# A change to a kernel

A Trainium2 kernel in raw Bass. Each change is traced through the code before it is run; then its result is given, and at the end why.

## The inputs

The reference program's inputs, by name, type and shape:

~~~text
x: float32 [6250, 128]
src: int32 [206250]
dst: int32 [206250]
edge_weight: float32 [206250]
L0_gnn_W: float32 [128, 128]
L0_gnn_W_gate: float32 [128, 1]
L0_gnn_b_gate: float32 [1]
L1_gnn_W: float32 [128, 128]
L1_gnn_b: float32 [128]
L2_gnn_W_msg: float32 [256, 128]
L2_gnn_b_msg: float32 [128]
L2_gnn_W_upd: float32 [256, 128]
L2_gnn_b_upd: float32 [128]
L3_gnn_hyperedge_weight: float32 [6250]
L3_gnn_W: float32 [128, 128]
L3_gnn_b: float32 [128]
L3_gnn_gamma: float32 [128]
L3_gnn_beta: float32 [128]
~~~

## The kernel

This version passes the check below. Parts that the changes do not touch are left out, as marked.

~~~python
from contextlib import ExitStack
import concourse.bass as bass
import numpy as np
from concourse import mybir
from concourse.bass import IndirectOffsetOnAxis
F32, I32, BF16, F16 = mybir.dt.float32, mybir.dt.int32, mybir.dt.bfloat16, mybir.dt.float16
ALU = mybir.AluOpType
ACT = mybir.ActivationFunctionType
AX = mybir.AxisListType
P = 128
NODES, EDGES = 6250, 206250
TILES = -(-NODES // P)
LAST = NODES - (TILES - 1) * P
WD = 2
WCOLS = WD * TILES
GROUPS = 25
WINDOWS = GROUPS * P
HOT = 8
TILE_HOTS = P // WD // HOT
HALF = HOT // 2
PAIRS = HOT // 2
WEIGHTS = 2
HOT_SLOTS = 3
ALIGN = 16
SAMPLES = 102
RUN = ALIGN * SAMPLES
ROWS = P * SAMPLES
BLOCKS = P // ALIGN
FILLED = EDGES // RUN
NO_NODE = 16384
FITS = P // ALIGN - 1
LOW = 2048.0
TOGETHER = 4
WIDE = P + 2
CHUNKS = -(-EDGES // P)
PADDED = CHUNKS * P
BATCH = 5
BATCHES = -(-GROUPS // BATCH)
LOT_BANKS = (3, 6, 7)
THREE = -(-TILES // 3)
PARTS = 2 * P + 2
EPS = 1e-5
SLOTS = 6
LAP = 2 * SLOTS
W_UP, H_UP = 256.0, 64.0
W_MAX, W0_MAX = 2.0, 4.0
SET = 7
FOURS = -(-TILES // 4)
HALVES = 2 * TILE_HOTS
FULL = TILES + TILES % 2
PARTED = FULL + WEIGHTS * TILES
FIRST = 6
HALF_TILES = (range(0, 4 * FIRST), range(4 * FIRST, TILES))
HOMES = (((0, 1), (2, 3)), ((4, 5), (0, 2)), ((1, 3), (4, 0)), ((5, 2), (1, 4)), ((3, 0), (5, 1)), ((2, 4), (3, 5)))
KEYS = 2 * P
GROUP_WORDS = KEYS + WEIGHTS * P
SET_COLS = HALF * WD
ESIZE = {F32: 4, I32: 4, BF16: 2, F16: 2}
def row(t, j):
    if isinstance(j, int):
        return t[:, j]
    return t[:, bass.ds(j, 1)].rearrange("p a f -> p (a f)")
def slab(t, j):
    if isinstance(j, int):
        return t[j]
    return t[bass.ds(j, 1)].rearrange("a p n -> (a p) n")
def on(j, lag=0):
    return not isinstance(j, int) or 0 <= j - lag < TILES
def later(j, n):
    return not isinstance(j, int) or j >= n
def fours_at(c, h):
    if c % 2:
        return range(h - 1, h) if 1 <= h <= FIRST else range(0)
    return range(FIRST + h, FIRST + h + 1) if FIRST + h < FOURS else range(0)
def pair_of(k, c):
    return k * (SLOTS // 2) + c // 2
def home(c, half):
    return HOMES[c // 2 % len(HOMES)][c % 2][half]
def load_at(ph, c):
    return (ph - 1) * TILES + c
def sum_bank(ph, j, c):
    return j if ph == 1 and isinstance(j, int) and j < TOGETHER else c % 2
def pair_at(c):
    return (c // 2 + 2) % (SLOTS // 2)
def tiles_loop(eng, body, lag):
    peel = LAP + 1
    for j in range(peel):
        body(j, 0, j)
    with eng.Fori(0, (TILES - peel) // LAP) as k:
        for u in range(LAP):
            body(k * LAP + (peel + u), k * (LAP // SLOTS), peel + u)
    for j in range(TILES, TILES + lag):
        body(j, 0, j)
def lot_tiles(n):
    return slice(4 * n, min(4 * n + 4, TILES))
def batch(m):
    return range(m * BATCH, min(m * BATCH + BATCH, GROUPS))
def hot_at(c, h):
    return (c * TILE_HOTS + h) % HOT_SLOTS
def unit_at(c, u):
    return (c + u) % 3
def before_at(b, c, u):
    return (b, c, u - 2) if u >= 2 else (1 - b, c - 1, u + HALVES - 2)
class Chain:
    def __init__(self, eng, sem, start=0):
        self.eng, self.sem, self.start, self.n = eng, sem, start, 0
    def __call__(self, ins):
        self.n += 1
        ins.then_inc(self.sem, 1)
        self.eng.wait_ge(self.sem, self.start + self.n)
    def mark(self, ins):
        self.n += 1
        ins.then_inc(self.sem, 1)
        return self.start + self.n
    def wait(self, n):
        self.eng.wait_ge(self.sem, n)
def gnn_kernel(nc, x, src, dst, edge_weight, w0, wg0, bg0, w1, b1, wm, bm, wu, bu, hyper, w3, b3, gamma, beta, out):
    ctx = ExitStack()
    with ctx:
        sems = {}
        def s(name):
            if name not in sems:
                sems[name] = ctx.enter_context(nc.semaphore(name))
            return sems[name]
        place = [16512]
        def at(name, shape, dt, offset):
            size = int(np.prod(shape[1:])) * ESIZE[dt]
            return nc.alloc_sbuf_tensor_at(name, shape, dt, offset=offset), offset + -(-size // 32) * 32
        def keep(name, shape, dt):
            t, place[0] = at(name, shape, dt, place[0])
            return t
        src_pad = nc.dram_tensor("src_pad", (PADDED,), I32).ap()
        dst_pad = nc.dram_tensor("dst_pad", (PADDED,), I32).ap()
        w_pad = nc.dram_tensor("w_pad", (PADDED,), I32).ap()
        table = nc.dram_tensor("edge_table", (ROWS, 3 * ALIGN), I32).ap()
        groups = nc.dram_tensor("edge_groups", (GROUPS + 1, P, GROUP_WORDS), F16).ap()
        by_source = nc.dram_tensor("counts_by_source", (FULL // 2, P, TILES, 2, P), F16).ap()
        g_dram = nc.dram_tensor("gated_parts", (TILES, P, 2 * P), F16).ap()
        X = keep("X", [P, TILES, P], F32)
        ident = keep("ident", [P, P], F32)
        minus16 = keep("minus16", [P, P], F16)
        w0g = keep("w0g", [P, P + 1], F32)
        w1t = keep("w1t", [P, P], F32)
        w3s = keep("w3s", [P, P], F32)
        w_h = keep("w_h", [P, 2, P], F32)
        w_s = keep("w_s", [P, P], F32)
        b1s = keep("b1s", [P, P], F32)
        bus = keep("bus", [P, P], F32)
        bmu = keep("bmu", [P, P], F32)
        cols = keep("cols", [P, 8], F32)
        stats = keep("stats", [P, TILES, 6], F32)
        rstd = keep("rstd", [P, TILES], F32)
        nmr = keep("nmr", [P, TILES], F32)
        extra = keep("extra", [P, TILES, 2], F32)
        indeg = keep("indeg", [P, TILES], F32)
        binv = keep("binv", [P, TILES], F32)
        hyp = keep("hyp", [P, TILES], F32)
        t49 = keep("t49", [P, 3, TILES], F32)
        small = keep("small", [P, SLOTS, 8], F32)
        flag = keep("flag", [P, 1], I32)
# ... lines 161 to 168 left out
        stage, o = at("stage", [P, 2, PARTED, P], F16, o)
        wt_at = o
        wt, o = at("wt", [P, 6, WEIGHTS, len(HALF_TILES[1]), P], F16, o)
# ... lines 172 to 178 left out
        rec, _ = at("rec", [P, GROUPS, BLOCKS, 3, ALIGN], I32, o)
# ... lines 180 to 184 left out
        before, r = at("before", [P, P], F32, r)
        ones, r = at("ones", [P, P], F32, r)
        diff, r = at("diff", [P, P], I32, r)
# ... lines 188 to 200 left out
        viol, _ = at("viol", [P, RUN], BF16, o)
# ... lines 202 to 209 left out
        first, o = at("first", [P, GROUPS], I32, o)
# ... lines 211 to 215 left out
        h_dram = nc.dram_tensor("gathered_rows", (TILES * P, WIDE), F32).ap()
        Ha, o = at("Ha", [P, TILES, PARTS], F16, base0)
        Hb, o = at("Hb", [P, TILES, PARTS], F16, o)
        a_turned, _ = at("a_turned", [P, SLOTS // 2, TILES, 2, P], F16, o)
# ... lines 220 to 245 left out
        OT, _ = at("OT", [P, TILES, P], F32, base0)
        ybig, _ = at("ybig", [P, 3, 4, P], F32, o2 - 2 * SET * P * 4)
        ps = ctx.enter_context(nc.psum_tensor("ps", [P, 8, 512], F32))
        def a_slot(ph, c, i):
            if ph == 4:
                return a_turned[:, pair_at(c), i, c % 2]
            return a_tiles[:, load_at(ph, c) % SLOTS, i]
        def two_tiles(j):
            cols = by_source.rearrange("i p j a d -> p i j (a d)")
            return cols[:, :, j] if isinstance(j, int) else cols[:, :, bass.ds(j, 1)].rearrange("p i j n -> p i (j n)")
        def vec(ap):
            return ap.rearrange("(a b) -> a b", a=1)
        def spread(ap, n):
            return bass.AP(ap.tensor, 0, [[0, P], [1, n]])
        block = ctx.enter_context(nc.Block())
        def branch(eng, layers):
            eng.wait_ge(s("flag"), 1)
            found = eng.value_load(flag[0:1, 0:1], min_val=0, max_val=8 * P)
            with eng.If(found == 0):
                layers(False)
            with eng.Else():
                layers(True)
        def counts_stored(eng):
            eng.wait_ge(s("stored0"), 16 * 25)
            eng.wait_ge(s("stored1"), 16 * 24)
        @block.sync
        def _(sp):
            def run_in(to, of, over, done, nth):
                tail = P - P // 4
                sp.dma_start(to[0:tail, 0:RUN + over], bass.AP(of.tensor, 0, [[RUN, tail], [1, RUN + over]])).then_inc(s(done), 16)
                sp.wait_ge(s("run_pads"), nth)
                sp.dma_start(to[tail:FILLED, 0:RUN + over], bass.AP(of.tensor, tail * RUN, [[RUN, FILLED - tail], [1, RUN + over]])).then_inc(s(done), 16)
                sp.dma_start(to[FILLED:FILLED + 1, 0:EDGES - FILLED * RUN], vec(of[FILLED * RUN:EDGES])).then_inc(s(done), 16)
            run_in(dst_run, dst, 1, "dst_in", 1)
            run_in(w_run, edge_weight, 0, "w_in", 2)
# ... lines 281 to 287 left out
            def store_groups(m):
                lot = batch(m)
                sp.wait_ge(s("meta_w"), m + 1)
                sp.wait_ge(s("keys_in"), 16 * (m + 1))
                to = groups[lot.start:lot.stop].rearrange("n e x -> e n x")
                sp.dma_start(to[:, :, 0:KEYS], keys_b[:, m % 2]).then_inc(s("meta_stored"), 16)
                sp.dma_start(to[:, :, KEYS:], weights_b[:, m % 2]).then_inc(s("meta_stored"), 16)
            def turn_keys(m):
                sp.wait_ge(s("pre"), m + 1)
                if m >= 2:
                    sp.wait_ge(s("meta_stored"), 32 * (m - 1))
                sp.dma_start_transpose(keys_b[:, m % 2].rearrange("e n (a x) -> e (n a) x", a=2),
                                       pre[:].rearrange("q n a e -> q (n a e)")).then_inc(s("keys_in"), 16)
                if m:
                    store_groups(m - 1)
                sp.dma_start_transpose(turned_w[:].rearrange("e a (n q) -> e (a n) q", q=P),
                                       pre_w[:].rearrange("q a n e -> q (a n e)")).then_inc(s("weights_turned"), 16)
            def store_gated(c):
                sp.wait_ge(s("g_parts"), c + 1)
                tiles = slice(c * SET, (c + 1) * SET)
                sp.dma_start(g_dram[tiles].rearrange("i p n -> p i n"), G[:, tiles].rearrange("p i a f -> p i (a f)")).then_inc(s("g_stored"), 16)
            for m in range(3):
                turn_keys(m)
            sp.wait_ge(s("meta_stored"), 32)
            for n in range(2):
                sp.dma_start(meta[:, n], groups[n]).then_inc(s(f"meta_in{n}"), 16)
# ... lines 314 to 321 left out
            spare = (BATCHES - 1) % 2
            sp.dma_start(groups[GROUPS, :, 0:KEYS], keys_b[:, spare, 0]).then_inc(s("meta_stored"), 16)
            sp.dma_start(groups[GROUPS, :, KEYS:], weights_b[:, spare, 0]).then_inc(s("meta_stored"), 16)
            store_gated(SET - 1)
            def layers(general):
                if general:
# ... lines 328 to 337 left out
                    return
                sp.wait_ge(s("g_stored"), 16 * SET)
                sp.wait_ge(s("meta_stored"), 32 * (BATCHES + 1))
                def hand_on(j, k, c):
                    b, pair = c % 2, pair_of(k, c)
                    if b:
                        sp.wait_ge(s("hot_ready"), j * TILE_HOTS + TILE_HOTS)
                        to = (c // 2 + 2) % 2
                        of = groups[pair + 2] if isinstance(j, int) else groups[bass.ds(pair + 2, 1)].rearrange("a e x -> (a e) x")
                        sp.dma_start(meta[:, to], of).then_inc(s(f"meta_in{to}"), 16)
                    if b and later(j, 2):
                        sp.wait_ge(s("four_done"), (pair - 1) * FOURS + FIRST)
                    elif later(j, 4):
                        sp.wait_ge(s("four_done"), (pair - 1) * FOURS)
                    def turn(a, done, turned):
                        part = slice(a * P, (a + 1) * P)
                        sp.wait_ge(s(done), (j + 1) * HALVES)
                        sp.dma_start(g_in[:, c % 4, part], slab(g_dram, j)[:, part]).then_inc(s(f"g_loaded{b}"), 16)
                        for half, tiles in enumerate(HALF_TILES):
                            first = FULL + a * TILES + tiles.start
                            sp.dma_start_transpose(wt[:, home(c, half), a, 0:len(tiles)],
                                                   stage[:, b, first:first + len(tiles)].rearrange("p i d -> p (i d)")).then_inc(s(turned), 16)
                    turn(0, "hi_done", f"hi_turned{b}")
                    sp.dma_start(two_tiles(j), stage[:, b, 0:FULL].rearrange("p (i a) d -> p i (a d)", a=2)).then_inc(s(f"stored{b}"), 16)
                    turn(1, "lo_done", f"lo_turned{b}")
                tiles_loop(sp, hand_on, 0)
                def load_counts(ph, j, c):
                    q = load_at(ph, c) % SLOTS
                    sp.dma_start(a_tiles[:, q].rearrange("p (i a) d -> p i (a d)", a=2), two_tiles(j)).then_inc(s(f"a_in{q}"), 16)
                sp.wait_ge(s("stored1"), 16 * (TILES // 2))
                sp.wait_ge(s("stored0"), 16 * (TILES // 2))
                sp.wait_ge(s("lo_turned1"), 32 * (TILES // 2))
                sp.wait_ge(s("hi_turned1"), 32 * (TILES // 2))
                for j in (1, 2):
                    load_counts(1, j, j)
                counts_stored(sp)
                sp.wait_ge(s("lo_turned0"), 32 * GROUPS)
                sp.wait_ge(s("hi_turned0"), 32 * GROUPS)
                load_counts(1, 0, 0)
                sp.wait_ge(s("added"), FOURS * GROUPS)
                for j in (3, 4, 5):
                    load_counts(1, j, j)
                for ph in (1, 2, 3, 4):
                    def step(j, k, c, ph=ph):
                        if not on(j) or (ph == 1 and not later(j, SLOTS)):
                            return
                        if ph < 4:
                            if later(j, SLOTS):
                                sp.wait_ge(s(f"sum_done{ph}"), j - (SLOTS - 1))
                            elif ph > 1:
                                sp.wait_ge(s(f"sum_done{ph - 1}"), TILES - SLOTS + 1 + c)
                            load_counts(ph, j, c)
                        elif c % 2 == 0:
                            if later(j, SLOTS):
                                sp.wait_ge(s("sum_done4"), j - (SLOTS - 2))
# ... lines 393 to 398 left out
            def general_sum(ph):
                sp.wait_ge(s("g_rows_all"), ph + 1)
                sp.dma_start(h_dram.rearrange("(i p) f -> p i f", p=P), rows_all[:]).then_inc(s("g_table"), 16)
                with sp.Fori(0, CHUNKS) as c:
                    sp.wait_ge(s("g_free"), c + (ph * (CHUNKS + 1) + 1))
                    for a, b in enumerate((src_pad, dst_pad, w_pad)):
                        sp.dma_start(edge_in[:, a:a + 1], b[bass.ds(c * P, P)].rearrange("(a b) -> a b", b=1)).then_inc(s("g_in"), 16)
            branch(sp, layers)
            for n in range(FOURS - 1):
                sp.wait_ge(s("x_out"), n + 1)
                sp.dma_start(out[n * 4 * P:(n + 1) * 4 * P].rearrange("(i p) f -> p i f", p=P), X[:, lot_tiles(n), :]).then_inc(s("out_stored"), 16)
            sp.wait_ge(s("x_out"), FOURS)
            sp.dma_start(out[(TILES - 1) * P:NODES], X[0:LAST, TILES - 1, :]).then_inc(s("out_stored"), 16)
            sp.wait_ge(s("out_stored"), 16 * FOURS)
        @block.gpsimd
        def _(pool):
            g = nc.gpsimd
            g.iota(io_b[:], pattern=[[1, P], [0, 2]], base=0, channel_multiplier=0, allow_small_or_imprecise_dtypes=True).then_inc(s("iotas"), 1)
            g.iota(diff[:], pattern=[[1, P]], base=0, channel_multiplier=-1).then_inc(s("iotas"), 1)
            g.iota(basei[:], pattern=[[-TILES * WD * P, GROUPS]], base=0, channel_multiplier=-TILES * WD).then_inc(s("iotas"), 1)
            g.memset(X[:, TILES - 1, :], 0.0).then_inc(s("x_zero"), 1)
# ... lines 420 to 428 left out
            for n in range(GROUPS):
                g.indirect_dma_start(out=rec[:, n].rearrange("p k a b -> p (k a b)"), out_offset=None, in_=table,
                                     in_offset=IndirectOffsetOnAxis(ap=first[:, n:n + 1], axis=0)).then_inc(s(f"rec_in{n // BATCH}"), 16)
            def interleave(m):
                pool.wait_ge(s("weights_turned"), 16 * (m + 1))
                if m >= 2:
                    pool.wait_ge(s("meta_stored"), 32 * (m - 1))
                to = weights_b[:, m % 2].rearrange("p n (q a b) -> p a n q b", q=P // 2, b=2)
                for a in range(WEIGHTS):
                    last = g.tensor_copy(to[:, a], turned_w[:, a].rearrange("p (n q b) -> p n q b", n=BATCH, b=2))
                last.then_inc(s("meta_w"), 1)
            def high_parts(c):
                pool.wait_ge(s("h0_done"), (c + 1) * SET)
                g.tensor_copy(G[:, c * SET:(c + 1) * SET, 0], H0[:, c * SET:(c + 1) * SET]).then_inc(s("g_high"), 1)
            interleave(0)
            interleave(1)
# ... lines 445 to 454 left out
            def layers(general):
                if not general:
                    return
                pool.wait_ge(s("keys_in"), 16 * BATCHES)
                g.iota(gio[:], pattern=[[1, P]], base=0, channel_multiplier=0, allow_small_or_imprecise_dtypes=True)
                g.iota(shift[:], pattern=[[-P, TILES]], base=0, channel_multiplier=0, allow_small_or_imprecise_dtypes=True).then_inc(s("g_iotas"), 1)
# ... lines 461 to 469 left out
        def _(pe):
            mm, tr = nc.tensor.matmul, nc.tensor.transpose
            pe.wait_ge(s("hot_samples"), 1)
            for f in range(SAMPLES):
                last = mm(ps[:, 2, 0:GROUPS], hot_b[:, f // 2, :, f % 2], hot_g[:, f // 2, :, f % 2], start=f == 0, stop=f == SAMPLES - 1)
            last.then_inc(s("hist_ps"), 1)
            pe.wait_ge(s("weights_in"), 16 * 17)
            pe.wait_ge(s("consts"), 1)
            tr(ps[:, 0, 0:P], wraw[:, 0], ident[:])
            tr(ps[:, 0, P:2 * P], wraw[:, 1], ident[:])
            tr(ps[:, 0, 3 * P:4 * P], hrows[:], ident[:])
            tr(ps[:, 0, 2 * P:3 * P], wraw[:, 2], ident[:]).then_inc(s("w_ps"), 1)
            pe.wait_ge(s("hist"), 1)
            mm(ps[:, 3, 0:GROUPS], before[:], hist[:], start=True, stop=True)
# ... lines 484 to 488 left out
            for j in range(TILES + 1):
                if j < TILES:
                    pe.wait_ge(s("h0_row"), j + 1)
                    if j >= 2:
                        pe.wait_ge(s("h0_copied"), j - 1)
                    tr(ps[:, 4 + j % 2, 0:P], hs0[:, j % SLOTS], ident[:]).then_inc(s("h0_turned"), 1)
                if j >= 1:
                    t, lot = j - 1, (j - 1) // 3
# ... lines 497 to 503 left out
            def general_sum(ph):
                with pe.Fori(0, CHUNKS) as c:
                    with pe.Fori(0, TILES) as j:
                        pe.wait_ge(s("g_hot"), (c + ph * CHUNKS) * TILES + j + 1)
                        mm(ps[:, 0, 0:WIDE], one_hot[:], picked[:], start=True, stop=True).then_inc(s("g_mm"), 1)
            def layers(general):
                def sum_four(n, cp, g, both=True):
                    f, e = n * FOURS + g, (cp + g) % 2
                    if not (isinstance(n, int) and n * FOURS + g < 2):
                        pe.wait_ge(s("added"), f - 1)
                    half = int(g >= FIRST)
                    for i in range(4 * g, min(4 * g + 4, TILES)):
                        o = ps[:, 6 + e, (i % 4) * P:(i % 4 + 1) * P]
                        for b in range(1 + both):
                            c = 2 * cp + b
                            at_ = wt[:, home(c, half), :, i - HALF_TILES[half].start]
                            mm(o, at_[:, 0], g_in[:, c % 4, 0:P], start=i % 4 == 0 and b == 0, stop=False, skip_group_check=True)
                            mm(o, at_[:, 0], g_in[:, c % 4, P:2 * P], start=False, stop=False, skip_group_check=True)
                            last = mm(o, at_[:, 1], g_in[:, c % 4, 0:P], start=False, stop=True, skip_group_check=True)
                    last.then_inc(s("four_done"), 1)
                def take_high(b, c, u):
                    o = ps[:, 2 * unit_at(c, u) + 1, 0:HALF * WCOLS].rearrange("p (i x) -> p i x", i=TILES)
                    mm(o, minus16[:], stage[:, b, FULL:FULL + TILES, u * SET_COLS:(u + 1) * SET_COLS], start=False, stop=True, skip_group_check=True).then_inc(s("low_left"), 1)
                def half_windows(j, b, c, u):
                    n = j * HALVES + u
                    if later(j, 1) or u >= 2:
                        pe.wait_ge(s("hi_done"), n - 1)
                        take_high(*before_at(b, c, u))
                    if later(j, 1) or u >= 3:
                        pe.wait_ge(s("lo_done"), n - 2)
                    h, bank = hot_at(c, u // 2), 2 * unit_at(c, u)
                    for v in range(HALF):
                        win = (u % 2) * HALF + v
                        into = lambda k: ps[:, bank + k, 0:HALF * WCOLS].rearrange("p (i x) -> p i x", i=TILES)[:, :, v * WD:(v + 1) * WD]
                        rows_ = hot_r[:, h, win // 2, :, win % 2]
                        codes = lambda a: hot_c[:, h, win // 2, a, :, win % 2].rearrange("p (i d) -> p i d", i=TILES)
                        mm(into(0), rows_, codes(0), start=v == 0, stop=True, skip_group_check=True)
                        mm(into(1), rows_, codes(1), start=v == 0, stop=False, skip_group_check=True)
                        last = mm(into(1), rows_, codes(2), start=False, stop=True, skip_group_check=True)
                    last.then_inc(s("unit_done"), 1)
                def loaded(n, b):
                    pe.wait_ge(s(f"hi_turned{b}"), (n + 1) * 32)
                    pe.wait_ge(s(f"lo_turned{b}"), (n + 1) * 32)
                    pe.wait_ge(s(f"g_loaded{b}"), (n + 1) * 32)
                def build(j, k, c):
                    back = 1 + (c % 2 == 0)
                    n, cp = pair_of(k, c) - back, c // 2 - back
                    for h in range(TILE_HOTS):
                        pe.wait_ge(s("hot_ready"), j * TILE_HOTS + (h + 1))
                        half_windows(j, c % 2, c, 2 * h)
                        half_windows(j, c % 2, c, 2 * h + 1)
                        for g in fours_at(c, h):
                            if not isinstance(n, int) or n >= 0:
                                if g == 0:
                                    loaded(n, 0)
                                    loaded(n, 1)
                                sum_four(n, cp, g)
                if general:
                    general_sum(0)
                else:
                    tiles_loop(pe, build, 0)
                    for u in (HALVES - 2, HALVES - 1):
                        pe.wait_ge(s("hi_done"), (TILES - 1) * HALVES + u + 1)
                        take_high(0, TILES - 1, u)
                    for n in (GROUPS - 2, GROUPS - 1):
                        for b in range(1 + (n < GROUPS - 1)):
                            loaded(n, b)
                        for g in range(FOURS):
                            sum_four(n, n, g, n < GROUPS - 1)
                for ph in (1, 2, 3, 4):
                    moving = Hb if ph % 2 == 0 else Ha
                    def first_tiles():
                        for part in range(SET):
                            pe.wait_ge(s("h_ready1"), part + 1)
                            for j in (1, 2, 0, 3):
                                if part == 0:
                                    pe.wait_ge(s(f"a_in{load_at(1, j) % SLOTS}"), (load_at(1, j) // SLOTS + 1) * 16)
                                for i in range(part * SET, (part + 1) * SET):
                                    last = mm(ps[:, sum_bank(1, j, j), 0:PARTS], a_slot(1, j, i), Ha[:, i], start=i == 0, stop=i == TILES - 1, skip_group_check=True)
                                if part == SET - 1 and j == 3:
                                    last.then_inc(s("sum_done1"), TOGETHER)
                    def step(j, k, c, ph=ph, moving=moving):
                        q = c % SLOTS
                        if ph == 1 and not general and isinstance(j, int) and j < TOGETHER:
                            if j == 0:
                                first_tiles()
                        elif on(j) and not general:
# ... lines 591 to 597 left out
                            for i in range(TILES):
                                last = mm(ps[:, sum_bank(ph, j, c), 0:PARTS], a_slot(ph, c, i), moving[:, i], start=i == 0, stop=i == TILES - 1)
                            last.then_inc(s(f"sum_done{ph}"), 1)
                        if ph != 3 and on(j, 1):
                            t, d = j - 1, c - 1
# ... lines 603 to 605 left out
                            if ph == 2:
                                pe.wait_ge(s("hrow_ready"), t + 1)
                                tr(ps[:, 4 + d % 2, P:2 * P], hrow[:, d % SLOTS], ident[:])
                            tr(ps[:, 4 + d % 2, 0:P], agg[:, d % SLOTS], ident[:]).then_inc(s(f"t_done{ph}"), 1)
                        if ph != 3 and on(j, 2):
                            t, d = j - 2, c - 2
# ... lines 612 to 620 left out
                            else:
                                last = mm(o[:, 0:P], w3s[:], aggt[:, d % SLOTS, 0], start=True, stop=True)
                            last.then_inc(s(f"mm_done{ph}"), 1)
                    if general:
                        general_sum(ph)
# ... lines 626 to 631 left out
            for n in range(FOURS):
                pe.wait_ge(s("y_ready"), n + 1)
                if n >= 4:
                    pe.wait_ge(s("x_out"), n - 3)
                tiles = lot_tiles(n)
                for i in range(tiles.stop - tiles.start):
                    last = tr(ps[:, 4 + n % 4, i * P:(i + 1) * P], ybig[:, n % 3, i], ident[:])
                last.then_inc(s("y_turned"), 1)
        @block.vector
        def _(dve):
            v = nc.vector
            tail = P - P // 4
            v.memset(dst_run[tail:P], NO_NODE).then_inc(s("run_pads"), 1)
            v.memset(w_run[tail:P], 0.0).then_inc(s("run_pads"), 1)
            v.memset(src_run[tail:P], 0).then_inc(s("run_pads"), 1)
            dve.wait_ge(s("iotas"), 3)
            v.tensor_scalar(ident[:], diff[:], 0, None, ALU.is_equal)
            v.tensor_scalar(minus16[:], diff[:], 0, -1.0, ALU.is_equal, ALU.mult)
            v.tensor_scalar(before[:], diff[:], 0, None, ALU.is_gt)
            v.tensor_copy(basef[:], basei[:])
            v.memset(ones[:], 1.0).then_inc(s("consts"), 1)
            dve.wait_ge(s("consts"), 1)
            ch = Chain(dve, s("dve"))
            dve.wait_ge(s("dst_in"), 48)
            runs = dst_run[:, 0:RUN].rearrange("p (n a) -> p n a", a=ALIGN)[:, :, 0]
            v.tensor_scalar(smp[:, 0], runs, 1, P - 1, ALU.logical_shift_right, ALU.bitwise_and)
            ch(v.tensor_scalar(smp[:, 1], runs, 8, None, ALU.logical_shift_right))
            ch(v.tensor_copy(smpf[:], smp[:]))
            sample = lambda a, n: smpf[:, a].rearrange("p (f b) -> p f b", b=2).unsqueeze(2).to_broadcast([P, SAMPLES // 2, n, 2])
            v.tensor_tensor(hot_g[:], io_b[:, 0:GROUPS].unsqueeze(1).to_broadcast([P, SAMPLES // 2, GROUPS, 2]), sample(1, GROUPS), ALU.is_equal)
            v.tensor_tensor(hot_b[:], io_b[:].unsqueeze(1).to_broadcast([P, SAMPLES // 2, P, 2]), sample(0, P), ALU.is_equal).then_inc(s("hot_samples"), 1)
            blocks = lambda t: t.rearrange("p (n b) -> p n b", b=ALIGN)
            v.tensor_copy(tab[:, :, 1], blocks(dst_run[:, 0:RUN]))
            dve.wait_ge(s("w_in"), 48)
            v.tensor_copy(tab[:, :, 2].bitcast(F32), blocks(w_run[:])).then_inc(s("tab_keys"), 1)
            def norm(ph):
                c = Chain(dve, s("norm"), ph * 3)
                half = lambda a: stats[:, :, a]
                v.tensor_tensor(t49[:, 0], half(1), half(4), ALU.add)
                v.tensor_tensor(t49[:, 1], half(1), half(4), ALU.subtract)
                c(v.tensor_tensor(t49[:, 2], half(2), half(5), ALU.add))
                v.tensor_tensor(t49[:, 1], t49[:, 1], t49[:, 1], ALU.mult)
                c(v.tensor_scalar(t49[:, 2], t49[:, 2], 1.0 / P, EPS, ALU.mult, ALU.add))
                v.scalar_tensor_tensor(t49[:, 1], t49[:, 1], 0.25, t49[:, 2], ALU.mult, ALU.add).then_inc(s("var"), 1)
                dve.wait_ge(s("std"), ph + 1)
                c(v.reciprocal(rstd[:], t49[:, 1]))
                v.scalar_tensor_tensor(nmr[:], t49[:, 0], -0.5, rstd[:], ALU.mult, ALU.mult).then_inc(s("normed"), 1)
# ... lines 679 to 683 left out
            for j in range(TILES):
                last = v.bn_stats(stats[:, j], X[:, j])
            last.then_inc(s("stats"), 1)
            dve.wait_ge(s("hist_ps"), 1)
            v.tensor_copy(hist[:], ps[:, 2, 0:GROUPS]).then_inc(s("hist"), 1)
# ... lines 689 to 700 left out
            ch(v.tensor_tensor(tot[:, 1], tot[:, 2], ps[:, 3, 0:GROUPS], ALU.add))
            v.tensor_scalar(first[:], tot[:, 1], -1.0, 0.0, ALU.add, ALU.max).then_inc(s("first_ready"), 1)
            dve.wait_ge(s("stats"), 1)
            norm(0)
# ... lines 705 to 750 left out
            for j in range(TILES + SET + 3):
# ... lines 752 to 760 left out
                for c in range(SET):
                    if j == max(30 + 3 * c, SET * c + SET + 8):
                        dve.wait_ge(s("g_high"), c + 1)
                        v.tensor_tensor(G[:, c * SET:(c + 1) * SET, 1], H0[:, c * SET:(c + 1) * SET], G[:, c * SET:(c + 1) * SET, 0], ALU.subtract).then_inc(s("g_parts"), 1)
            dve.wait_ge(s("iotas"), 5)
            def degrees(c, scale=1.0):
                c(v.tensor_copy(indeg[:], extra[:, :, 0]))
                v.tensor_scalar(t49[:, 0], indeg[:], 1.0, None, ALU.max)
                c(v.tensor_scalar(t49[:, 1], indeg[:], 0.0, None, ALU.is_gt))
                c(v.reciprocal(t49[:, 2], t49[:, 0]))
                c(v.scalar_tensor_tensor(binv[:], t49[:, 2], scale, t49[:, 1], ALU.mult, ALU.mult))
            def general_sum(ph):
                to, of = (0, 1) if ph in (0, 4) else (1, 0)
                v.memset(acc[:], 0.0).then_inc(s("g_free"), 1)
                dve.wait_ge(s("g_free"), ph * (CHUNKS + 1) + 1)
                with dve.Fori(0, CHUNKS) as n:
                    c = Chain(dve, s("g_chain"), (n + ph * CHUNKS) * 2)
                    dve.wait_ge(s("g_in"), (n + (ph * CHUNKS + 1)) * 48)
                    if ph == 0:
                        v.tensor_copy(keys[:, 1:2], edge_in[:, 2:3].bitcast(F32))
                    else:
                        v.tensor_scalar(keys[:, 1:2], edge_in[:, 1:2], float(NODES), None, ALU.is_lt)
                    c(v.tensor_copy(keys[:, 0:1], edge_in[:, to:to + 1]))
                    v.tensor_scalar(pick[:], edge_in[:, of:of + 1], float(NODES - 1), None, ALU.min).then_inc(s("g_pick"), 1)
                    c(v.tensor_scalar(keys[:, 2:], shift[:], keys[:, 0:1], None, ALU.add))
                    dve.wait_ge(s(f"g_picked{ph}"), n * 16 + 16)
                    v.memset(small[:, 0, 7:8], 0.0).then_inc(s("g_free"), 1)
                    with dve.Fori(0, TILES) as j:
                        v.tensor_scalar(one_hot[:], gio[:], keys[:, bass.ds(j + 2, 1)], keys[:, 1:2], ALU.is_equal, ALU.mult).then_inc(s("g_hot"), 1)
                        dve.wait_ge(s("g_mm"), (n + ph * CHUNKS) * TILES + j + 1)
                        v.tensor_tensor(row(acc, j), row(acc, j), ps[:, 0, 0:WIDE], ALU.add).then_inc(s("g_add"), 1)
                        dve.wait_ge(s("g_add"), (n + ph * CHUNKS) * TILES + j + 1)
            def layers(general):
                def hots(j, k, c, h):
# ... lines 795 to 805 left out
                    key = lambda a, n: lanes[:, a, at_pair:at_pair + PAIRS].unsqueeze(2).to_broadcast([P, PAIRS, n, 2])
                    v.tensor_tensor(hot_c[:, b, :, 0], iota_c[:].rearrange("p i d a -> p (i d) a").unsqueeze(1).to_broadcast([P, PAIRS, WCOLS, 2]), key(1, WCOLS), ALU.is_equal).then_inc(s("hot_codes"), 1)
                    v.tensor_tensor(hot_r[:, b], iota_r[:].unsqueeze(1).to_broadcast([P, PAIRS, P, 2]), key(0, P), ALU.is_equal)
                    dve.wait_ge(s("hot_codes"), hot + 1)
                    v.tensor_tensor(hot_c[:, b, :, 1:1 + WEIGHTS], hot_c[:, b, :, 0].unsqueeze(2).to_broadcast([P, PAIRS, WEIGHTS, WCOLS, 2]),
                                    weights[:, at_pair:at_pair + PAIRS].unsqueeze(3).to_broadcast([P, PAIRS, WEIGHTS, WCOLS, 2]), ALU.mult).then_inc(s("hot_ready"), 1)
                def add_four(n, cp, g):
                    f, e = n * FOURS + g, (cp + g) % 2
                    lo, hi = 4 * g, min(4 * g + 4, TILES)
                    dve.wait_ge(s("four_done"), f + 1)
                    if not (isinstance(n, int) and n == 0):
                        dve.wait_ge(s("added"), f - (FOURS - 1))
                    xs = X[:, lo:hi].rearrange("p i f -> p (i f)")
                    v.scalar_tensor_tensor(xs, ps[:, 6 + e, 0:(hi - lo) * P], 1.0 / (W_UP * H_UP), xs, ALU.mult, ALU.add).then_inc(s("added"), 1)
                def build(j, k, c):
                    for h in range(TILE_HOTS):
                        hots(j, k, c, h)
                        back = 1 + (c % 2 == 0 or h < 2)
                        n, cp = pair_of(k, c) - back, c // 2 - back
                        for g in fours_at(c if h >= 2 else c - 1, (h - 2) % TILE_HOTS):
                            if not isinstance(n, int) or n >= 0:
                                add_four(n, cp, g)
                def row_stats(g):
                    dve.wait_ge(s("added"), FOURS * (GROUPS - 1) + g + 1)
                    for i in range(4 * g, min(4 * g + 4, TILES)):
                        v.bn_stats(stats[:, i], X[:, i])
# ... lines 832 to 841 left out
                else:
                    dve.wait_ge(s("g_parts"), SET)
                    v.tensor_scalar(w_h[:], w_h[:], 1.0 / LOW, None, ALU.mult)
                    tiles_loop(dve, build, 0)
# ... lines 846 to 853 left out
                def split():
                    for c in range(SET):
                        dve.wait_ge(s("split_h"), c + 1)
                        tiles = slice(c * SET, (c + 1) * SET)
                        v.tensor_scalar(Ha[:, tiles, 0:P], hbig[:, c % 2], 1.0 / LOW, None, ALU.mult).then_inc(s("split_hi"), 1)
                        dve.wait_ge(s("split_hi"), c + 1)
                        v.scalar_tensor_tensor(Ha[:, tiles, P:2 * P], Ha[:, tiles, 0:P], -LOW, hbig[:, c % 2], ALU.mult, ALU.add).then_inc(s("h_ready1"), 1)
                def next_rows(ph, j, c):
                    at_ = lambda n: (j - n, (c - n) % SLOTS)
                    part = lambda to, t, a, z: to[:, t, a:z] if isinstance(t, int) else to[:, bass.ds(t, 1), a:z].rearrange("p a f -> p (a f)")
                    col = lambda to, t: to[:, t:t + 1] if isinstance(t, int) else to[:, bass.ds(t, 1)]
                    to = Hb if ph == 1 else Ha
                    if on(j, 5):
                        t, z = at_(5)
                        dve.wait_ge(s("new_row"), t + 1 + (ph - 1) * TILES)
                        v.tensor_scalar(part(to, t, 0, P), hnew[:, z, 0], 1.0 / LOW, None, ALU.mult).then_inc(s("new_high"), 1)
                    if on(j, 2):
                        t, z = at_(2)
                        v.bn_stats(stat[:, z], row(X, t)).then_inc(s("row_stats"), 1)
                        dve.wait_ge(s("row_stats"), t + 1 + (ph - 1) * TILES)
                    if on(j, 4):
                        dve.wait_ge(s("row_std"), j - 3 + (ph - 1) * TILES)
                    if on(j, 5):
                        t, z = at_(5)
                        dve.wait_ge(s("new_high"), t + 1 + (ph - 1) * TILES)
                        v.scalar_tensor_tensor(part(to, t, P, 2 * P), part(to, t, 0, P), -LOW, hnew[:, z, 0], ALU.mult, ALU.add).then_inc(s(f"h_ready{ph + 1}"), 1)
                    if on(j, 2):
                        t, z = at_(2)
                        v.bn_aggr(mvs[:, z], stat[:, z]).then_inc(s("row_var"), 1)
                    if on(j, 4):
                        t, z = at_(4)
                        v.reciprocal(col(rstd, t), sds[:, z:z + 1]).then_inc(s("row_inv"), 1)
                        dve.wait_ge(s("row_inv"), t + 1 + (ph - 1) * TILES)
                        v.scalar_tensor_tensor(col(nmr, t), mvs[:, z, 0:1], -1.0, col(rstd, t), ALU.mult, ALU.mult).then_inc(s("row_norm"), 1)
                e = Chain(dve, s("g_after")) if general else None
                for ph in (1, 2, 3, 4):
# ... lines 890 to 924 left out
                    def step(j, k, c, ph=ph):
# ... lines 926 to 963 left out
                        if ph in (1, 2) and on(j, 2):
# ... lines 965 to 979 left out
                            if general:
                                last.then_inc(s(f"dve_g{ph}"), 1)
                                dve.wait_ge(s(f"dve_g{ph}"), t + 1)
                                v.bn_stats(row(stats, t), row(X, t))
                            else:
                                last.then_inc(s("x_new"), 1)
                                dve.wait_ge(s("x_new"), t + 1 + (ph - 1) * TILES)
                        if ph in (1, 2) and not general:
# ... lines 988 to 1010 left out
            for n in range(FOURS):
                dve.wait_ge(s("y_turned"), n + 1)
                tiles = lot_tiles(n)
                xs = X[:, tiles].rearrange("p i f -> p (i f)")
                v.tensor_tensor(xs, xs, ps[:, 4 + n % 4, 0:(tiles.stop - tiles.start) * P], ALU.add).then_inc(s("x_out"), 1)
        @block.scalar
        def _(act):
            a = nc.scalar
            def std(ph, scale=1.0):
                act.wait_ge(s("var"), ph + 1)
                a.activation(t49[:, 1], t49[:, 1], ACT.Sqrt, scale=scale).then_inc(s("std"), 1)
                act.wait_ge(s("normed"), ph + 1)
            def relu_row(to, j):
                col = lambda t: t[:, j:j + 1] if isinstance(j, int) else t[:, bass.ds(j, 1)]
                return a.activation(to, row(X, j), ACT.Relu, bias=col(nmr), scale=col(rstd))
            for to, of in ((w0g[:, 0:P], w0), (w0g[:, P:P + 1], wg0), (w3s[:], w3), (w_h[:, 0], wu[0:P]),
# ... lines 1027 to 1029 left out
                           (cols[:, 2:3], gamma.rearrange("(a b) -> a b", b=1)), (cols[:, 3:4], beta.rearrange("(a b) -> a b", b=1))):
                act.dma_start(to, of).then_inc(s("weights_in"), 16)
            act.wait_ge(s("x_zero"), 2)
            act.dma_start(hrows[0:TILES - 1, :], hyper[0:(TILES - 1) * P].rearrange("(i p) -> i p", p=P)).then_inc(s("weights_in"), 16)
            act.dma_start(hrows[TILES - 1:TILES, 0:LAST], vec(hyper[(TILES - 1) * P:NODES])).then_inc(s("weights_in"), 16)
            act.wait_ge(s("src_in"), 48)
            a.copy(tab[:, :, 0], src_run[:].rearrange("p (n b) -> p n b", b=ALIGN)).then_inc(s("tab_src"), 1)
            std(0)
            act.wait_ge(s("eps"), 2)
# ... lines 1039 to 1055 left out
            def layers(general):
                def low_parts(b, c, u):
                    of = ps[:, 2 * unit_at(c, u) + 1, 0:HALF * WCOLS].rearrange("p (i x) -> p i x", i=TILES)
                    a.copy(stage[:, b, FULL + TILES:PARTED, u * SET_COLS:(u + 1) * SET_COLS], of).then_inc(s("lo_done"), 1)
                def build(j, k, c):
                    b, n = c % 2, k * (SLOTS // 2) + c // 2
                    for u in range(HALVES):
                        if later(j, 1) or u >= 2:
                            act.wait_ge(s("low_left"), j * HALVES + (u - 1))
                            if u == 2 and later(j, 2):
                                act.wait_ge(s(f"lo_turned{b}"), n * 32)
                            low_parts(*before_at(b, c, u))
                        if u == 0 and later(j, 2):
                            act.wait_ge(s(f"stored{b}"), n * 16)
                            act.wait_ge(s(f"hi_turned{b}"), n * 32)
                        act.wait_ge(s("unit_done"), j * HALVES + (u + 1))
                        bank = 2 * unit_at(c, u)
                        of = ps[:, bank:bank + 2, 0:HALF * WCOLS].rearrange("p k (i x) -> p k i x", i=TILES)
                        a.copy(stage[:, b, 0:2 * FULL].rearrange("p (k i) d -> p k i d", k=2)[:, :, 0:TILES, u * SET_COLS:(u + 1) * SET_COLS], of).then_inc(s("hi_done"), 1)
                if not general:
                    for b in range(2):
                        a.activation(stage[:, b, TILES], minus16[:], ACT.Copy, scale=0.0)
                    tiles_loop(act, build, 0)
                    for u in (HALVES - 2, HALVES - 1):
                        act.wait_ge(s("low_left"), (TILES - 1) * HALVES + u + 1)
                        low_parts(0, TILES - 1, u)
                def next_rows(ph, j, c):
                    if on(j, 4):
                        act.wait_ge(s("row_norm"), j - 3 + (ph - 1) * TILES)
                    if on(j, 3):
                        z = (c - 3) % SLOTS
                        act.wait_ge(s("row_var"), j - 2 + (ph - 1) * TILES)
                        a.activation(sds[:, z:z + 1], mvs[:, z, 1:2], ACT.Sqrt, bias=cols[:, 6:7], scale=1.0 / (LOW * LOW)).then_inc(s("row_std"), 1)
                    if on(j, 4):
                        relu_row(hnew[:, (c - 4) % SLOTS, 0], j - 4).then_inc(s("new_row"), 1)
                for ph in (1, 2, 3, 4):
                    if ph == 1 or (general and ph < 4):
                        std(ph, 1.0 if general else 1.0 / (LOW * LOW))
                        if general:
                            with act.Fori(0, TILES) as i:
                                to = rows_all[:, bass.ds(i, 1), 0:P].rearrange("p a f -> p (a f)")
                                relu_row(to, i).then_inc(s("g_h"), 1)
                    if ph == 1 and not general:
                        if ph == 1:
                            counts_stored(act)
                        for c in range(SET):
                            if c >= 2:
                                act.wait_ge(s("h_ready1"), c - 1)
                            for i in range(SET):
                                last = relu_row(hbig[:, c % 2, i], c * SET + i)
                            last.then_inc(s("split_h"), 1)
                    def step(j, k, c, ph=ph):
                        q = c % SLOTS
# ... lines 1109 to 1120 left out
                        if ph != 3 and on(j, 1):
# ... lines 1122 to 1125 left out
                            n = 2 if ph == 2 else 1
                            a.copy(aggt[:, d % SLOTS, 0:n].rearrange("p a f -> p (a f)"), ps[:, 4 + d % 2, 0:n * P]).then_inc(s(f"aggt_ready{ph}"), 1)
                        if ph in (1, 2) and not general:
                            next_rows(ph, j, c)
# ... lines 1130 to 1139 left out
            for n in range(FOURS):
# ... lines 1141 to 1143 left out
                y = ybig[:, n % 3, 0:tiles.stop - tiles.start].rearrange("p i n -> p (i n)")
                a.activation(y, OT[:, tiles].rearrange("p i n -> p (i n)"), ACT.Relu, bias=fin[:, 7:8], scale=fin[:, 5:6]).then_inc(s("y_ready"), 1)
_INS = ["x", "src", "dst", "edge_weight", "L0_gnn_W", "L0_gnn_W_gate", "L0_gnn_b_gate", "L1_gnn_W", "L1_gnn_b",
        "L2_gnn_W_msg", "L2_gnn_b_msg", "L2_gnn_W_upd", "L2_gnn_b_upd", "L3_gnn_hyperedge_weight", "L3_gnn_W",
        "L3_gnn_b", "L3_gnn_gamma", "L3_gnn_beta"]
def kernel(**inputs):
# ... lines 1150 to 1153 left out
    for name in _INS:
        a = np.ascontiguousarray(inputs[name])
        arrays[f"in_{name}"] = a
        args.append(nc.dram_tensor(f"in_{name}", a.shape, mybir.dt.from_np(a.dtype), kind="ExternalInput").ap())
    out = nc.dram_tensor("out_x", (NODES, P), F32, kind="ExternalOutput").ap()
# ... lines 1159 to 1162 left out
~~~

## The check

Each version is built for the chip and then run in the instruction-level simulator with its race detector on. The run must end, and the outputs must be finite and agree with the reference within bounds. A version can fail by a data race, a semaphore race, a deadlock, NaN or inf, wrong values, a read of memory that it has not written, or a refusal by the build. The simulator fills memory that was never written with NaN and refuses most reads of bytes that still belong to an earlier tile.

## Change 1, to the kernel above

~~~diff
--- before.py
+++ after.py
@@ -51,6 +51,10 @@
 PARTED = FULL + WEIGHTS * TILES
 FIRST = 6
 HALF_TILES = (range(0, 4 * FIRST), range(4 * FIRST, TILES))
+TURN_STEPS = (1, 3, 4, 6)
+TURN_BLOCKS = 4
+TURN_FIRST = TILES - 2 * TURN_BLOCKS
+BY_DMA = (HALF_TILES[0], range(HALF_TILES[1].start, TURN_FIRST))
 HOMES = (((0, 1), (2, 3)), ((4, 5), (0, 2)), ((1, 3), (4, 0)), ((5, 2), (1, 4)), ((3, 0), (5, 1)), ((2, 4), (3, 5)))
 KEYS = 2 * P
 GROUP_WORDS = KEYS + WEIGHTS * P
@@ -72,6 +76,9 @@
     if c % 2:
         return range(h - 1, h) if 1 <= h <= FIRST else range(0)
     return range(FIRST + h, FIRST + h + 1) if FIRST + h < FOURS else range(0)
+def turned_tiles(r):
+    first = TURN_FIRST + r % 2 * TURN_BLOCKS
+    return first, first - HALF_TILES[1].start
 def pair_of(k, c):
     return k * (SLOTS // 2) + c // 2
 def home(c, half):
@@ -139,6 +146,7 @@
         X = keep("X", [P, TILES, P], F32)
         ident = keep("ident", [P, P], F32)
         minus16 = keep("minus16", [P, P], F16)
+        ident16 = keep("ident16", [P, P], F16)
         w0g = keep("w0g", [P, P + 1], F32)
         w1t = keep("w1t", [P, P], F32)
         w3s = keep("w3s", [P, P], F32)
@@ -353,7 +361,7 @@
                         part = slice(a * P, (a + 1) * P)
                         sp.wait_ge(s(done), (j + 1) * HALVES)
                         sp.dma_start(g_in[:, c % 4, part], slab(g_dram, j)[:, part]).then_inc(s(f"g_loaded{b}"), 16)
-                        for half, tiles in enumerate(HALF_TILES):
+                        for half, tiles in enumerate(BY_DMA):
                             first = FULL + a * TILES + tiles.start
                             sp.dma_start_transpose(wt[:, home(c, half), a, 0:len(tiles)],
                                                    stage[:, b, first:first + len(tiles)].rearrange("p i d -> p (i d)")).then_inc(s(turned), 16)
@@ -368,9 +376,11 @@
                 sp.wait_ge(s("stored0"), 16 * (TILES // 2))
                 sp.wait_ge(s("lo_turned1"), 32 * (TILES // 2))
                 sp.wait_ge(s("hi_turned1"), 32 * (TILES // 2))
+                sp.wait_ge(s("pe_turned"), (TILES - 1) * 4)
                 for j in (1, 2):
                     load_counts(1, j, j)
                 counts_stored(sp)
+                sp.wait_ge(s("pe_turned"), TILES * 4)
                 sp.wait_ge(s("lo_turned0"), 32 * GROUPS)
                 sp.wait_ge(s("hi_turned0"), 32 * GROUPS)
                 load_counts(1, 0, 0)
@@ -541,7 +551,19 @@
                         mm(into(1), rows_, codes(1), start=v == 0, stop=False, skip_group_check=True)
                         last = mm(into(1), rows_, codes(2), start=False, stop=True, skip_group_check=True)
                     last.then_inc(s("unit_done"), 1)
+                def turn_blocks(t, b, r, f, e):
+                    if not (isinstance(f, int) and f < 2):
+                        pe.wait_ge(s("added"), f - 1)
+                    pe.wait_ge(s("hi_done" if r < 2 else "lo_done"), (t + 1) * HALVES)
+                    if not (isinstance(t, int) and t * 4 + r == 0):
+                        pe.wait_ge(s("turned_out"), t * 4 + r)
+                    i, _ = turned_tiles(r)
+                    to = ps[:, 6 + e, 0:TURN_BLOCKS * P // 2].bitcast(F16)
+                    for x in range(TURN_BLOCKS):
+                        last = tr(to[:, x * P:(x + 1) * P], stage[:, b, FULL + r // 2 * TILES + i + x], ident16[:])
+                    last.then_inc(s("pe_turned"), 1)
                 def loaded(n, b):
+                    pe.wait_ge(s("turned_out"), (n * 2 + b + 1) * 4)
                     pe.wait_ge(s(f"hi_turned{b}"), (n + 1) * 32)
                     pe.wait_ge(s(f"lo_turned{b}"), (n + 1) * 32)
                     pe.wait_ge(s(f"g_loaded{b}"), (n + 1) * 32)
@@ -551,12 +573,17 @@
                     for h in range(TILE_HOTS):
                         pe.wait_ge(s("hot_ready"), j * TILE_HOTS + (h + 1))
                         half_windows(j, c % 2, c, 2 * h)
+                        if h in TURN_STEPS and later(j, 1):
+                            r, g = TURN_STEPS.index(h), fours_at(c, h)[0]
+                            turn_blocks(j - 1, 1 - c % 2, r, n * FOURS + g, (cp + g) % 2)
                         half_windows(j, c % 2, c, 2 * h + 1)
                         for g in fours_at(c, h):
                             if not isinstance(n, int) or n >= 0:
                                 if g == 0:
                                     loaded(n, 0)
                                     loaded(n, 1)
+                                if h in TURN_STEPS:
+                                    pe.wait_ge(s("turned_out"), (j - 1) * 4 + TURN_STEPS.index(h) + 1)
                                 sum_four(n, cp, g)
                 if general:
                     general_sum(0)
@@ -569,6 +596,10 @@
                         for b in range(1 + (n < GROUPS - 1)):
                             loaded(n, b)
                         for g in range(FOURS):
+                            if n == GROUPS - 2 and g in TURN_STEPS:
+                                r = TURN_STEPS.index(g)
+                                turn_blocks(TILES - 1, 0, r, n * FOURS + g, (n + g) % 2)
+                                pe.wait_ge(s("turned_out"), (TILES - 1) * 4 + r + 1)
                             sum_four(n, n, g, n < GROUPS - 1)
                 for ph in (1, 2, 3, 4):
                     moving = Hb if ph % 2 == 0 else Ha
@@ -647,6 +678,7 @@
             dve.wait_ge(s("iotas"), 3)
             v.tensor_scalar(ident[:], diff[:], 0, None, ALU.is_equal)
             v.tensor_scalar(minus16[:], diff[:], 0, -1.0, ALU.is_equal, ALU.mult)
+            v.tensor_scalar(ident16[:], diff[:], 0, None, ALU.is_equal)
             v.tensor_scalar(before[:], diff[:], 0, None, ALU.is_gt)
             v.tensor_copy(basef[:], basei[:])
             v.memset(ones[:], 1.0).then_inc(s("consts"), 1)
@@ -1072,6 +1104,22 @@
                         bank = 2 * unit_at(c, u)
                         of = ps[:, bank:bank + 2, 0:HALF * WCOLS].rearrange("p k (i x) -> p k i x", i=TILES)
                         a.copy(stage[:, b, 0:2 * FULL].rearrange("p (k i) d -> p k i d", k=2)[:, :, 0:TILES, u * SET_COLS:(u + 1) * SET_COLS], of).then_inc(s("hi_done"), 1)
+                        if u % 2 == 0 and u // 2 in TURN_STEPS and later(j, 1):
+                            take_turned(j - 1, c - 1, TURN_STEPS.index(u // 2))
+                def take_turned(t, c, r):
+                    if isinstance(t, int) and t * 4 + r == 0:
+                        act.wait_ge(s("g_stored"), 16 * SET)
+                        act.wait_ge(s("meta_stored"), 32 * (BATCHES + 1))
+                    act.wait_ge(s("pe_turned"), t * 4 + r + 1)
+                    e = turn_bank(t, c, r)
+                    _, at_ = turned_tiles(r)
+                    a.copy(wt[:, home(c, 1), r // 2, at_:at_ + TURN_BLOCKS].rearrange("p i d -> p (i d)"),
+                           ps[:, 6 + e, 0:TURN_BLOCKS * P // 2].bitcast(F16)).then_inc(s("turned_out"), 1)
+                def turn_bank(t, c, r):
+                    if isinstance(t, int) and t == TILES - 1:
+                        return (GROUPS - 2 + TURN_STEPS[r]) % 2
+                    c = c + 1
+                    return (c // 2 - 1 - (c % 2 == 0) + fours_at(c, TURN_STEPS[r])[0]) % 2
                 if not general:
                     for b in range(2):
                         a.activation(stage[:, b, TILES], minus16[:], ACT.Copy, scale=0.0)
@@ -1079,6 +1127,8 @@
                     for u in (HALVES - 2, HALVES - 1):
                         act.wait_ge(s("low_left"), (TILES - 1) * HALVES + u + 1)
                         low_parts(0, TILES - 1, u)
+                    for r in range(len(TURN_STEPS)):
+                        take_turned(TILES - 1, TILES - 1, r)
                 def next_rows(ph, j, c):
                     if on(j, 4):
                         act.wait_ge(s("row_norm"), j - 3 + (ph - 1) * TILES)
~~~

### Trace

**Step 1. Hunks in order.**
- Constants: `TURN_STEPS` (1,3,4,6), `TURN_BLOCKS` 4, `TURN_FIRST` = 49-8 = 41, `BY_DMA` = tiles 0..23 and 24..40.
- `turned_tiles(r)`: first tile 41 or 45, with position 17 or 21 inside a `wt` home.
- `ident16`: 256 bytes per partition.
- SP: transposes of the second half shrink from 25 tiles to 17. New `pe_turned` waits (192, 196) precede `load_counts`.
- PE: `turn_blocks` writes PSUM bank 6+e, reads `stage`, increments `pe_turned`. New `turned_out` waits in `loaded`, `build` and the tail.
- DVE: writes `ident16` before `consts`.
- ACT: `take_turned` copies bank 6+e into `wt` and increments `turned_out`; `turn_bank` computes e; a tail of four calls follows the last `low_parts`.

**Step 2. Shapes and legality.** `to` is 256 fp32 words viewed as 512 fp16, 1 KiB in one bank. Four transposes fill 128 columns each, with fp16 input, identity and output. The Trainium skill's PSUM page says a transpose writes the input dtype uncast, and 2-byte elements land correctly in even, contiguous, 4-byte-aligned runs; each run is 256 bytes. ScalarE may read PSUM in any dtype. The destination `wt[:, home, a, 17:21]` or `21:25` is contiguous and inside length 25. Source indices reach 50+45+3 = 98 for high and 147 for low; `PARTED` is 148. Legal.

**Step 3. Coverage and orientation.** DMA fills positions 0..16 of the second home, PE/ACT 17..24: all 25. r=0,1 are high (`r // 2` = 0), r=2,3 low. The DMA gave wt[x,i,y] = stage[y,i,x]; a 128x128 transpose gives the same. There are still two DMAs per part, so 32 per tile on `hi_turned` and `lo_turned` holds.

**Step 4. Does PE read finished `stage` data?** At j=1, h=1, r=0 waits `hi_done` >= 16, all of tile 0. r=2 at h=4 waits `lo_done` >= 16; ACT's last two low copies of tile 0 run at its u=0,1 of j=1. Buffer is `1 - c % 2`, tile t's. The tail uses b=0 for tile 48 and waits 784 = 49*16. Closed.

**Step 5. Can ACT overwrite `stage` before PE has read it?** Tile t's buffer is rewritten in build t+2. ACT passes `pe_turned` >= t*4+4 at u=12 of build t+1, so its later writes are ordered.

**Step 6. Bank agreement.** PE: e = (cp+g)%2 with cp = c//2 - 1 - (c even). ACT receives c-1, adds 1 back and forms the same expression. At j=3, h=1: cp=0, g=0, bank 6 on both. At j=4, h=1: cp=0, g=7, bank 7 on both. Tail: (23+g)%2 on both. `fours_at` is non-empty for every listed h: odd gives 0,2,3,5, even gives 7,9,10,12. The loop starts at j=13 and its step of 12 advances the pair by 6, so parity and `HOMES` index repeat.

**Step 7. Does the transpose hit a bank in use?** Turn f waits `added` >= f-1, so four f-2, the last in that bank, is added. At j=1,2 n=-1 gives negative f and no wait; no sum has used the bank. Earlier lot use of banks 6 and 7 is partly in left-out lines; the DVE `hot_ready` and ACT `hi_done` waits put both engines past their prologues. The next transpose waits `turned_out` >= t*4+r, and the sum in the same step waits one more. The non-turn step h=2 follows a PE wait on the copy of h=1, or for j<3 has no sum. The transposes clear accumulation bits, but each four opens with `start=True` on its first matmul and all earlier groups are finished.

**Step 8. ACT now writes `wt` with no `four_done` wait. Is a reader still active?** The TensorE page says matmuls complete in program order, so `pe_turned` also covers earlier sums. Even t of pair p: at build t+1, h=1 every sum through pair p-2 is issued, matching SP's (p-1)*13. Odd t: at build t+1, h=1, four 6 of pair p-1 is already issued, covering SP's (p-1)*13+6. Tile 48 goes to home 1; its last user was tile 45, pair 22, finished before the tail. A DMA that later reuses a home waits for `four_done` of sums that had waited on `turned_out`. Closed.

**Step 9. First use of `wt` memory.** It may overlay the prologue buffers. `take_turned(0, 0, 0)` waits `g_stored` 112 and `meta_stored` 192, the waits SP has. Five batches give 160 and the spare group 32, so 192 is reachable.

**Step 10. Deadlock in the middle.** ACT at u=2h first does the low copy, then the high copy of unit 2h, then waits for the turn. PE issues unit 2h and then the turn, before unit 2h+1. Unit 2h's waits need ACT only through iteration 2h-1. Could PE's `added` wait stall? DVE adds f-2 at the latest right after `hots(h)`, and PE already has that `hot_ready`. The slot waits inside `hots` are left out. For j=13, h=1, `loaded` wants `turned_out` up to 12*4 = 48, all from earlier builds.

**Step 11. Tail.** `loaded(23, 1)` wants 192, reached in build 48. At g=1,3,4,6 PE turns tile 48; ACT has issued both last low copies (their `low_left` comes from the two `take_high` calls) and makes four matching copies. `loaded(24, 0)` wants 196, reached after g=6. `added` in the tail is the condition `sum_four` already needs; the DVE tail is left out.

**Step 12. Reuse after the build.** `load_counts` of 1 and 2 waits 192, all odd-buffer turns; of 0 waits 196. ACT passes 196 before `split_h`, so DVE's `Ha` writes in `split` follow PE's reads.

**Step 13. `ident16` and space.** It is written under its own name before `consts`, which PE awaits. The growth is 256 bytes; allocations are partly left out, so the total cannot be formed. `stage` plus `wt` is 152576 bytes, so memory is well filled and a small risk remains.

**Step 14. Weighing.** No fault was found. The riskiest access is ACT's write of `wt`, closed by `act.wait_ge(s("pe_turned"), t * 4 + r + 1)` together with PE's in-order completion. The bank sharing is closed by the `added` and `turned_out` waits. The forecast is a pass, with space as the residual doubt.

Verdict before the run: it passes the check (chance of passing: 82 in 100).

### Result

The version passed the check. It also gave the right result on a Trainium2 chip.

## Why change 1 passed

A near version failed with a data race:

~~~text
RaceCondition: Single-core race (core 0)
WRITE(wt_79) without proper synchronization with prior op READ(G_95) that updates g_stored to 80, but this WRITE only waited on g_stored >= 48. The prior op is SDMA packets on HWDGE queue of SP (qSPDynamicHW) engines 0,1,2,3,4,5,6,7,8,9,10,11,12,13,14,15 (#36 on engine 0).
Prior Instruction I-210 :  SP DMACopy wait:S[g_parts]>=5 out=[dt.float16@gated_parts_set+917504:[[256, 128], [32768, 7], [1, 256]]] in=[dt.float16@G_95_set+7168:[[12544, 128], [256, 7], [1, 256]]] queue=qSPDynamicHW mode=Copy oob_is_err=True cce_op=AluOpType.bypass single_packet=False ant_dge_precooked=True  update:S[g_stored]+=16
[cut]
~~~

From that version to this one:

~~~diff
--- before.py
+++ after.py
@@ -377,7 +377,9 @@
                 sp.wait_ge(s("lo_turned1"), 32 * (TILES // 2))
                 sp.wait_ge(s("hi_turned1"), 32 * (TILES // 2))
+                sp.wait_ge(s("pe_turned"), (TILES - 1) * 4)
                 for j in (1, 2):
                     load_counts(1, j, j)
                 counts_stored(sp)
+                sp.wait_ge(s("pe_turned"), TILES * 4)
                 sp.wait_ge(s("lo_turned0"), 32 * GROUPS)
                 sp.wait_ge(s("hi_turned0"), 32 * GROUPS)
@@ -1106,4 +1108,7 @@
                             take_turned(j - 1, c - 1, TURN_STEPS.index(u // 2))
                 def take_turned(t, c, r):
+                    if isinstance(t, int) and t * 4 + r == 0:
+                        act.wait_ge(s("g_stored"), 16 * SET)
+                        act.wait_ge(s("meta_stored"), 32 * (BATCHES + 1))
                     act.wait_ge(s("pe_turned"), t * 4 + r + 1)
                     e = turn_bank(t, c, r)
~~~

The change makes ScalarE a second writer of `wt`, whose bytes overlap the earlier tile `G`. SP reads `G` for its seven `store_gated` copies. SP's own writes to `wt` follow its waits on `g_stored` and `meta_stored`, but those waits do not hold ScalarE. The near version had only `act.wait_ge(s("pe_turned"), t * 4 + r + 1)` in `take_turned`. Its message names `WRITE(wt_79)` against `READ(G_95)`: I-210 raises `g_stored` to 80, while the write was ordered only after 48. The printed part of the message does not show the writing instruction. In the printed code only SP's transposes and the `a.copy` in `take_turned` write `wt`, and SP's transposes wait for the full count, so the writer is the `a.copy`.

This version waits for `g_stored` >= 16*7 = 112 and `meta_stored` >= 32*6 = 192 at t=0, r=0, before ScalarE's first `wt` write; later copies follow on the same in-order engine. The rule comes from the message and the DMA page: the full completion count proves that a transfer has ended, and a smaller one does not.

The two `pe_turned` waits on SP order `load_counts` after TensorE's last reads of `stage`. No run shows a version that lacks only those waits.

The trace in hindsight. The forecast was right. Step 9 decided it: it asked whether `wt` overlays prologue buffers and closed that with 112 and 192, both of which recount. The near message confirms the overlap with `G`. Step 14 instead ranks the `pe_turned` ordering as riskiest; it matters too, but it was present in the near version.

The bank parities, home 1 for tiles 45 and 48, the totals 192 and 196 and the 152576 bytes all recount.

Steps 7, 10, 11 and 13 leaned on left-out lines: the lot prologue, the slot waits in `hots`, the DVE tail and the space total. The simulator pass settles build, space and termination for this version, and the chip run separately gave the right result.

To carry over. To carry over, as a rule: when a second engine starts writing a buffer laid over an earlier tile, check that this engine itself is ordered, by its own wait or through an engine that waited, after the full completion counts of the DMAs still reading the old tile, not just that the first writer is.
